# A change to a kernel

A Trainium2 kernel in Tile for eight cores. Each change is traced through the code before it is run; then its result is given, and at the end why.

## The inputs

From the reference program:

~~~python
kernel_name = 'mk_metaformer_d1_conv_nchw256_42d1e8'
~~~

The reference program's inputs, by name, type and shape, before any split over the cores:

~~~text
x: bfloat16 [4, 256, 64, 64]
L0_conv_wq: bfloat16 [64, 256]
L0_conv_bq: bfloat16 [64]
L0_conv_wk: bfloat16 [64, 256]
L0_conv_bk: bfloat16 [64]
L0_conv_wv: bfloat16 [256, 256]
L0_conv_bv: bfloat16 [256]
L0_ffn_attention_mask: bfloat16 [8, 1, 1, 4096]
L0_ffn_wr: bfloat16 [256, 1]
L0_ffn_br: bfloat16 [1]
L0_ffn_w1: bfloat16 [256, 1024]
L0_ffn_b1: bfloat16 [1024]
L0_ffn_w2: bfloat16 [1024, 256]
L0_ffn_b2: bfloat16 [256]
~~~

## The kernel

This version passes the check below. Lines that stand in the diff are not repeated here, as marked.

~~~python
from contextlib import ExitStack
import concourse.bass as bass
from concourse import mybir
from concourse.masks import make_identity
from concourse.libnrt import PhysicalAddress, get_dma_mask_from_physical, logical_to_physical_core_id
F32 = mybir.dt.float32
BF = mybir.dt.bfloat16
ALU = mybir.AluOpType
ACTF = mybir.ActivationFunctionType
AX = mybir.AxisListType
GROUPS = [list(range(8))]
NROUND = 6
KVW = 4 * 258 + 2 * 128
PE = mybir.EngineType.PE
DVE = mybir.EngineType.DVE
ACT = mybir.EngineType.Activation
POOL = mybir.EngineType.Pool
SP = mybir.EngineType.SP
def route(arm, rank):
    phys = logical_to_physical_core_id(arm.logical - arm.logical % 8 + rank, arm.node_id_4)
    pa = PhysicalAddress.from_phys(phys, node_id=arm.node_id_4)
    return dict(pid=pa.pnc, routing_id=pa.rid, dma_engine_mask=get_dma_mask_from_physical(int(arm) % 128, phys))
def arrivals(arm, senders):
    me = int(arm) % 128
    base = arm.logical - arm.logical % 8
    total = 0
    for r in senders:
        src = logical_to_physical_core_id(base + r, arm.node_id_4)
        total += bin(get_dma_mask_from_physical(src, me)).count("1")
    return total
def input_shard_spec():
# ... lines 32 to 38 stand in the diff
    wq, bq = ins["L0_conv_wq"], ins["L0_conv_bq"]
    wk = ins["L0_conv_wk"]
    wv, bv = ins["L0_conv_wv"], ins["L0_conv_bv"]
    wr, br = ins["L0_ffn_wr"], ins["L0_ffn_br"]
    w1, b1 = ins["L0_ffn_w1"], ins["L0_ffn_b1"]
    w2, b2 = ins["L0_ffn_w2"], ins["L0_ffn_b2"]
    pid_s = nc.sync.partition_id()
    pid_v = nc.vector.partition_id()
    half = pid_s % 2
    batch_v = pid_v // 2
    with ExitStack() as es:
        cp = es.enter_context(tc.sbuf_pool(name="const", bufs=1))
        wp = es.enter_context(tc.sbuf_pool(name="work", bufs=2))
        att = tc.sbuf_pool(name="att", bufs=1)
        at = att.__enter__()
        pre = tc.sbuf_pool(name="pre", bufs=1)
        pp = pre.__enter__()
        wvs = pp.tile([128, 2, 256], BF, name="wvs")
        nc.scalar.dma_start(out=wvs[:], in_=wv[:, :].rearrange("(t p) c -> p t c", p=128))
        wqk = pp.tile([128, 256], BF, name="wqk")
        nc.scalar.dma_start(out=wqk[0:64, :], in_=wk[:, :])
        nc.scalar.dma_start(out=wqk[64:128, :], in_=wq[:, :])
        xs = pp.tile([128, 2, 2048], BF, name="xs")
        for g in range(4):
            nc.sync.dma_start(
# ... lines 64 to 78 stand in the diff
        nc.sync.dma_start(out=w2s[:], in_=w2[:, :].rearrange("(t p) d -> p t d", p=128))
        b1s = cp.tile([128, 8], BF, name="b1s")
        nc.sync.dma_start(out=b1s[:], in_=b1[:].rearrange("(t p) -> p t", p=128), allow_slow_non_contiguous=True)
        b2s = cp.tile([128, 2], BF, name="b2s")
# ... lines 83 to 88 stand in the diff
        nc.gpsimd.memset(ones[:], 1.0)
        nhalf = cp.tile([128, 8], F32, name="nhalf")
        nc.gpsimd.memset(nhalf[:], -0.5)
        kvo = [at.tile([128, KVW], BF, name=f"kvo{g}") for g in range(4)]
        kvr = [at.tile([128, KVW], BF, name=f"kvr{g}") for g in range(4)]
        for g in range(4):
            nc.gpsimd.memset(kvo[g][:, 0:1032].rearrange("p (a b) -> p a b", b=258)[:, :, 256:258], 1.0)
        def v_of(mt):
            t = (kvo if mt < 16 else kvr)[(mt % 16) // 4]
            return t[:, (mt % 4) * 258 : (mt % 4) * 258 + 257]
        def k_of(pair):
            t = (kvo if pair < 8 else kvr)[(pair % 8) // 2]
            return t[:, 1032 + (pair % 2) * 128 : 1032 + (pair % 2) * 128 + 128]
        qT = cp.tile([128, 2048], BF, name="qT")
        xT = at.tile([128, 16, 256], F32, name="xT")
        uT = cp.tile([128, 2, 2048], BF, name="uT")
        baseT = cp.tile([128, 2, 2048], BF, name="baseT")
        uu = cp.tile([128, 16, 256], BF, name="uu")
# ... lines 107 to 237 stand in the diff
                for g in range(4):
# ... lines 239 to 275 stand in the diff
                (recv,) = cc.sems
# ... lines 277 to 307 stand in the diff
                nc.vector.tensor_scalar(
                    out=uu[:, ti, :], in0=tt[:, nt, :], scalar1=mv[:, nt, 0:1], scalar2=ve[:, nt : nt + 1],
# ... lines 310 to 355 stand in the diff
        alls = [ap_.tile([128, 2, 8, 512], BF, name=f"all{ch}") for ch in range(4)]
# ... lines 357 to 379 stand in the diff
                            py[dh][:], lhsT=w2s[:, ht, dh * 128 : (dh + 1) * 128], rhs=hT[:, ht, :],
                            start=(ht == 0), stop=(ht == 7),
                        )
                for ht in range(8):
                    ph = psf.tile([128, 512], F32, name="ph", bufs=2)
                    for h in range(2):
                        nc.tensor.matmul(
# ... lines 387 to 402 stand in the diff
                wq = cp.tile([128, NROUND, 32], F32, name="wq")
                nc.vector.tensor_scalar(
                    out=wq[:, 0, :].rearrange("p (a b) -> p a b", b=16), in0=every[:, bass.ds(batch_v * 2, 2), :],
                    scalar1=binv[:], scalar2=0.5, op0=ALU.mult, op1=ALU.add,
                )
                wn = cp.tile([128, 16], F32, name="wn")
                lo = lo0
                for r in range(NROUND):
                    cm = wp.tile([128, 15, 32], BF, name="cm")
                    nc.vector.scalar_tensor_tensor(
                        out=cm[:], in0=wq[:, r, :].unsqueeze(1).to_broadcast([128, 15, 32]), scalar=lo[:],
                        in1=grid[:].unsqueeze(2).to_broadcast([128, 15, 32]), op0=ALU.subtract, op1=ALU.is_gt,
                    )
                    cnt = wp.tile([128, 15], BF, name="cnt")
                    with nc.allow_low_precision(reason="counts up to 32 are exact"):
                        nc.vector.reduce_sum(cnt[:], cm[:], axis=AX.X)
                    yield
                    lo16 = wp.tile([128, 1], F32, name="lo16")
                    nc.vector.tensor_scalar(out=lo16[:], in0=lo[:], scalar1=16.0, scalar2=None, op0=ALU.mult)
                    if r + 1 < NROUND:
                        nc.vector.tensor_scalar(
                            out=wq[:, r + 1, :], in0=wq[:, r, :], scalar1=16.0, scalar2=None, op0=ALU.mult
                        )
                    else:
                        nc.vector.tensor_scalar(
                            out=wn[:], in0=wmine[:], scalar1=binv[:], scalar2=0.5, op0=ALU.mult, op1=ALU.add
                        )
# ... lines 430 to 436 stand in the diff
                    nc.vector.tensor_scalar(
                        out=ind[:], in0=pc[:], scalar1=2046.5, scalar2=lo16[:], op0=ALU.is_gt, op1=ALU.add, accum_out=lo2[:]
                    )
                    lo = lo2
# ... lines 441 to 460 stand in the diff
                        return
# ... lines 462 to 506 stand in the diff
~~~

## The check

Each version is built for the chip and then run in the instruction-level simulator with its race detector on. The run must end, and the outputs must be finite and agree with the reference within bounds. A version can fail by a data race, a semaphore race, a deadlock, NaN or inf, wrong values, a read of memory that it has not written, or a refusal by the build. The simulator fills memory that was never written with NaN and refuses most reads of bytes that still belong to an earlier tile. Tile gives a tile its slot at its first write; tiles of one tag take their slots in the order in which the code first writes them, while other ready work may be reordered; a deadlock over slots is found when the kernel is built. The race detector takes semaphore waits and drains, with what follows from them, as order. Queue order serves between TensorE's matmuls and transposes, except in the row-tile case below; on another engine it does not order a compute instruction's write after an earlier compute instruction's read, whatever the distance. It also counts as data races, when nothing orders them, two engines on one PSUM bank and 32-partition quadrant, reads included; two matmuls from different row tiles of one tiling mode into one bank and quadrant; and two Pool instructions in which different Q7 cores both read or both write the same 16 partitions, the cores being counted from each operand's start partition. A wait on an engine's compute instruction covers its earlier compute instructions. Most reads of SBUF or PSUM bytes last written under another tensor's name are refused, padding included.

## Change 1, to the kernel above

~~~diff
--- before.py
+++ after.py
@@ -32,7 +32,7 @@
     return {"x": (("core_a", "core_b"), None, None, None)}
 def kernel(tc, ins, outs):
     nc = tc.nc
-    with tc.manual_schedule(engines={PE}):
+    with tc.manual_schedule(engines={PE, DVE, ACT, POOL}):
         _kernel(tc, nc, ins, outs)
 def _kernel(tc, nc, ins, outs):
     x, out = ins["x"], outs[0]
@@ -64,15 +64,15 @@
                 out=xs[:, :, g * 512 : (g + 1) * 512].rearrange("p h (a b) -> p h a b", b=64),
                 in_=x[0].rearrange("(h p) a b -> p h a b", p=128)[:, :, bass.ds(half * 32 + g * 8, 8), :],
             )
+        bqd = cp.tile([128, 1], BF, name="bqd")
+        nc.sync.dma_start(out=bqd[0:64, :], in_=bq[:].unsqueeze(1))
+        nc.sync.dma_start(out=bqd[64:128, :], in_=bq[:].unsqueeze(1))
         bvb = cp.tile([128, 256], BF, name="bvb")
-        nc.scalar.dma_start(out=bvb[:], in_=bv[:].partition_broadcast(128))
-        bqd = cp.tile([128, 1], BF, name="bqd")
-        nc.scalar.dma_start(out=bqd[0:64, :], in_=bq[:].unsqueeze(1))
-        nc.scalar.dma_start(out=bqd[64:128, :], in_=bq[:].unsqueeze(1))
+        nc.sync.dma_start(out=bvb[:], in_=bv[:].partition_broadcast(128))
         wrb = cp.tile([128, 256], BF, name="wrb")
-        nc.scalar.dma_start(out=wrb[:], in_=wr[:, 0].partition_broadcast(128))
+        nc.sync.dma_start(out=wrb[:], in_=wr[:, 0].partition_broadcast(128))
         brb = cp.tile([128, 1], BF, name="brb")
-        nc.scalar.dma_start(out=brb[:], in_=br[:].partition_broadcast(128))
+        nc.sync.dma_start(out=brb[:], in_=br[:].partition_broadcast(128))
         w1s = cp.tile([128, 2, 1024], BF, name="w1s")
         nc.sync.dma_start(out=w1s[:], in_=w1[:, :].rearrange("(t p) h -> p t h", p=128))
         w2s = cp.tile([128, 8, 256], BF, name="w2s")
@@ -83,6 +83,8 @@
         nc.sync.dma_start(out=b2s[:], in_=b2[:].rearrange("(t p) -> p t", p=128), allow_slow_non_contiguous=True)
         warm = cp.tile([128, 512], BF, name="warm")
         nc.vector.memset(warm[:], 0.0)
+        warm2 = cp.tile([128, 1], BF, name="warm2")
+        nc.scalar.activation(out=warm2[:], in_=warm[:, 0:1], func=ACTF.Exp)
         ident = cp.tile([128, 128], BF, name="ident")
         make_identity(nc, ident[:])
         ones = cp.tile([128, 128], BF, name="ones")
@@ -107,131 +109,140 @@
         bb = cp.tile([128, 16, 256], BF, name="bb")
         wmine = cp.tile([128, 16], F32, name="wmine")
         yT = cp.tile([128, 2, 2048], BF, name="yT")
-        with (
-            tc.psum_pool(name="ps_a", bufs=1, reuse_waits="tile") as psa,
-            tc.manual_schedule(engines={PE, DVE, ACT, POOL}),
-        ):
-            for i in range(10):
-                pw = psa.tile([128, 512], F32, name="pw", tag="tr", bufs=2)
-                nc.tensor.matmul(pw[:], lhsT=warm[:, 0:128], rhs=warm[:], start=True, stop=True)
-            wb = cp.tile([128, 2, 384], BF, name="wb")
-            x2 = pp.tile([128, 2, 2048], BF, name="x2")
-            rstd = pp.tile([128, 16], F32, name="rstd")
-            pst = psa.tile([128, 16, 2], F32, name="pst")
-            def square(g):
-                sl = slice(g * 512, (g + 1) * 512)
-                nc.vector.tensor_tensor(out=x2[:, 0, sl], in0=xs[:, 0, sl], in1=xs[:, 0, sl], op=ALU.mult)
-                nc.scalar.activation(out=x2[:, 1, sl], in_=xs[:, 1, sl], func=ACTF.Square)
-            def sums(g):
-                for j in range(4 * g, 4 * g + 4):
-                    sj = slice(j * 128, (j + 1) * 128)
-                    for k, src in enumerate([xs, x2]):
-                        for h in range(2):
-                            nc.tensor.matmul(
-                                pst[:, j, k : k + 1], lhsT=src[:, h, sj], rhs=ones[:, 0:1],
-                                start=(j == 0 and k == 0 and h == 0), stop=(k == 1 and h == 1), skip_group_check=True,
-                            )
-            def scales(g2):
-                sl = slice(g2 * 8, g2 * 8 + 8)
-                t1 = wp.tile([128, 8], F32, name="t1")
-                nc.vector.tensor_scalar(out=t1[:], in0=pst[:, sl, 0], scalar1=1.0 / 256, scalar2=None, op0=ALU.mult)
-                nc.vector.tensor_tensor(out=t1[:], in0=t1[:], in1=t1[:], op=ALU.mult)
-                t2 = wp.tile([128, 8], F32, name="t2")
-                nc.vector.scalar_tensor_tensor(
-                    out=t2[:], in0=pst[:, sl, 1], scalar=1.0 / 256, in1=t1[:], op0=ALU.mult, op1=ALU.subtract
-                )
-                nc.vector.tensor_scalar(out=t2[:], in0=t2[:], scalar1=0.0, scalar2=1e-6, op0=ALU.max, op1=ALU.add)
-                nc.gpsimd.tensor_tensor(out=rstd[:, sl], in0=t2[:], in1=nhalf[:], op=ALU.pow)
-            rs = cp.tile([128, 3], F32, name="rs")
-            wc = pp.tile([128, 3, 256], BF, name="wc")
-            wsrc = [wvs[:, 0, :], wvs[:, 1, :], wqk[:]]
-            for i, src in enumerate(wsrc):
-                nc.vector.reduce_sum(rs[:, i : i + 1], src, axis=AX.X)
-            nc.vector.tensor_scalar(out=rs[:], in0=rs[:], scalar1=1.0 / 256, scalar2=None, op0=ALU.mult)
-            for i, src in enumerate(wsrc):
-                nc.vector.tensor_scalar(out=wc[:, i, :], in0=src, scalar1=rs[:, i : i + 1], scalar2=None, op0=ALU.subtract)
-            square(0)
-            for h in range(2):
-                pt = psa.tile([128, 384], BF, name="pt", tag="tr", bufs=2)
-                for i in range(3):
-                    nc.tensor.transpose(pt[:, i * 128 : (i + 1) * 128], wc[:, i, h * 128 : (h + 1) * 128], ident[:])
-                nc.vector.tensor_copy(out=wb[:, h, :], in_=pt[:])
-            def residual(g):
-                px = psa.tile([128, 1024], BF, name="px")
-                for j in range(4):
-                    for h in range(2):
-                        nc.tensor.transpose(
-                            px[:, (j * 2 + h) * 128 : (j * 2 + h + 1) * 128],
-                            xs[:, h, (g * 4 + j) * 128 : (g * 4 + j + 1) * 128], ident[:],
-                        )
-                nc.vector.tensor_tensor(
-                    out=xT[:, 4 * g : 4 * g + 4, :],
-                    in0=px[:].rearrange("p (a b) -> p a b", b=256),
-                    in1=bvb[:].unsqueeze(1).to_broadcast([128, 4, 256]),
-                    op=ALU.add,
-                )
-            def project(pr):
-                ps = psa.tile([128, 2, 512], F32, name="psx", bufs=2)
-                for j in range(2):
-                    sl = slice((pr * 2 + j) * 128, (pr * 2 + j + 1) * 128)
+        bank = es.enter_context(ExitStack())
+        low = bank.enter_context(tc.psum_pool(name="ps_low", bufs=1, reuse_waits="tile"))
+        upper = tc.psum_pool(name="ps_x", bufs=1, reuse_waits="tile")
+        psx = upper.__enter__()
+        turns = [0]
+        def bank_tile(shape, dt, name, at=None):
+            if at is None:
+                at = turns[0] % 3
+                turns[0] += 1
+            return low.tile(shape, dt, name=name, tag=f"b{at}")
+        for i in range(9):
+            pw = bank_tile([128, 512], F32, "pw")
+            nc.tensor.matmul(pw[:], lhsT=warm[:, 0:128], rhs=warm[:], start=True, stop=True)
+        wb = cp.tile([128, 2, 384], BF, name="wb")
+        x2 = pp.tile([128, 2, 2048], BF, name="x2")
+        rstd = pp.tile([128, 16], F32, name="rstd")
+        pst = bank_tile([128, 16, 2], F32, "pst", at=3)
+        def square(g):
+            sl = slice(g * 512, (g + 1) * 512)
+            nc.vector.tensor_tensor(out=x2[:, 0, sl], in0=xs[:, 0, sl], in1=xs[:, 0, sl], op=ALU.mult)
+            nc.scalar.activation(out=x2[:, 1, sl], in_=xs[:, 1, sl], func=ACTF.Square)
+        def sums(g):
+            for j in range(4 * g, 4 * g + 4):
+                sj = slice(j * 128, (j + 1) * 128)
+                for k, src in enumerate([xs, x2]):
                     for h in range(2):
                         nc.tensor.matmul(
-                            ps[:, j, 0:384], lhsT=xs[:, h, sl], rhs=wb[:, h, :], start=(h == 0), stop=(h == 1)
-                        )
-                return pr, ps
-            def evict(pr, ps):
-                r2 = rstd[:, pr * 2 : pr * 2 + 2]
-                kk = wp.tile([128, 2, 64], BF, name="kk")
-                nc.vector.tensor_tensor(
-                    out=kk[:], in0=ps[:, :, 256:320], in1=r2.unsqueeze(2).to_broadcast([128, 2, 64]), op=ALU.mult
-                )
-                qq = wp.tile([128, 2, 2, 64], BF, name="qq")
-                nc.vector.tensor_tensor(
-                    out=qq[:], in0=ps[:, :, 320:384].unsqueeze(2).to_broadcast([128, 2, 2, 64]),
-                    in1=r2.unsqueeze(2).unsqueeze(3).to_broadcast([128, 2, 2, 64]), op=ALU.mult,
-                )
+                            pst[:, j, k : k + 1], lhsT=src[:, h, sj], rhs=ones[:, 0:1],
+                            start=(j == 0 and k == 0 and h == 0), stop=(k == 1 and h == 1), skip_group_check=True,
+                        )
+        def scales(g):
+            sl = slice(g * 4, g * 4 + 4)
+            t0 = wp.tile([128, 4], F32, name="t0")
+            nc.vector.tensor_copy(out=t0[:], in_=pst[:, sl, 0])
+            t1 = wp.tile([128, 4], F32, name="t1")
+            nc.vector.tensor_tensor(out=t1[:], in0=t0[:], in1=t0[:], op=ALU.mult)
+            t2 = wp.tile([128, 4], F32, name="t2")
+            nc.vector.scalar_tensor_tensor(
+                out=t2[:], in0=pst[:, sl, 1], scalar=256.0, in1=t1[:], op0=ALU.mult, op1=ALU.subtract
+            )
+            nc.vector.tensor_scalar(out=t2[:], in0=t2[:], scalar1=0.0, scalar2=65536e-6, op0=ALU.max, op1=ALU.add)
+            nc.gpsimd.tensor_tensor(out=rstd[:, sl], in0=t2[:], in1=nhalf[:, 0:4], op=ALU.pow)
+        rs = cp.tile([128, 3], F32, name="rs")
+        wc = pp.tile([128, 3, 256], BF, name="wc")
+        wsrc = [wvs[:, 0, :], wvs[:, 1, :], wqk[:]]
+        for i, src in enumerate(wsrc):
+            nc.vector.reduce_sum(rs[:, i : i + 1], src, axis=AX.X)
+        nc.vector.tensor_scalar(out=rs[:], in0=rs[:], scalar1=1.0 / 256, scalar2=None, op0=ALU.mult)
+        for i, src in enumerate(wsrc):
+            nc.vector.tensor_scalar(
+                out=wc[:, i, :], in0=src, scalar1=rs[:, i : i + 1], scalar2=256.0, op0=ALU.subtract, op1=ALU.mult
+            )
+        square(0)
+        for h in range(2):
+            pt = bank_tile([128, 384], BF, "pt")
+            for i in range(3):
+                nc.tensor.transpose(pt[:, i * 128 : (i + 1) * 128], wc[:, i, h * 128 : (h + 1) * 128], ident[:])
+            nc.vector.tensor_copy(out=wb[:, h, :], in_=pt[:])
+        def residual(g):
+            px = bank_tile([128, 1024], BF, "px", at=g)
+            for j in range(4):
+                for h in range(2):
+                    nc.tensor.transpose(
+                        px[:, (j * 2 + h) * 128 : (j * 2 + h + 1) * 128],
+                        xs[:, h, (g * 4 + j) * 128 : (g * 4 + j + 1) * 128], ident[:],
+                    )
+            nc.vector.tensor_tensor(
+                out=xT[:, 4 * g : 4 * g + 4, :],
+                in0=px[:].rearrange("p (a b) -> p a b", b=256),
+                in1=bvb[:].unsqueeze(1).to_broadcast([128, 4, 256]),
+                op=ALU.add,
+            )
+        def project(pr):
+            ps = psx.tile([128, 2, 512], F32, name="psx", bufs=2)
+            for j in range(2):
+                sl = slice((pr * 2 + j) * 128, (pr * 2 + j + 1) * 128)
+                for h in range(2):
+                    nc.tensor.matmul(
+                        ps[:, j, 0:384], lhsT=xs[:, h, sl], rhs=wb[:, h, :], start=(h == 0), stop=(h == 1)
+                    )
+            return pr, ps
+        def evict(pr, ps):
+            r2 = rstd[:, pr * 2 : pr * 2 + 2]
+            kk = wp.tile([128, 2, 64], BF, name="kk")
+            nc.vector.tensor_tensor(
+                out=kk[:], in0=ps[:, :, 256:320], in1=r2.unsqueeze(2).to_broadcast([128, 2, 64]), op=ALU.mult
+            )
+            qq = wp.tile([128, 2, 2, 64], BF, name="qq")
+            nc.vector.tensor_tensor(
+                out=qq[:], in0=ps[:, :, 320:384].unsqueeze(2).to_broadcast([128, 2, 2, 64]),
+                in1=r2.unsqueeze(2).unsqueeze(3).to_broadcast([128, 2, 2, 64]), op=ALU.mult,
+            )
+            for j in range(2):
+                mt = pr * 2 + j
+                nc.scalar.activation(
+                    out=v_of(mt)[:, 0:256], in_=ps[:, j, 0:256], func=ACTF.Copy, scale=rstd[:, mt : mt + 1]
+                )
+            return kk, qq
+        def turn(g, kqs):
+            pk = bank_tile([128, 768], BF, "pk")
+            for i, (kk, qq) in enumerate(kqs):
+                nc.tensor.transpose(pk[:, i * 128 : (i + 1) * 128], kk[:].rearrange("p a b -> p (a b)"), ident[:])
                 for j in range(2):
-                    mt = pr * 2 + j
-                    nc.scalar.activation(
-                        out=v_of(mt)[:, 0:256], in_=ps[:, j, 0:256], func=ACTF.Copy, scale=rstd[:, mt : mt + 1]
-                    )
-                return kk, qq
-            def turn(g, kqs):
-                pk = psa.tile([128, 768], BF, name="pk", tag="tr", bufs=2)
-                for i, (kk, qq) in enumerate(kqs):
-                    nc.tensor.transpose(pk[:, i * 128 : (i + 1) * 128], kk[:].rearrange("p a b -> p (a b)"), ident[:])
-                    for j in range(2):
-                        nc.tensor.transpose(
-                            pk[:, 256 + (i * 2 + j) * 128 : 256 + (i * 2 + j + 1) * 128],
-                            qq[:, j].rearrange("p a b -> p (a b)"), ident[:],
-                        )
-                nc.vector.tensor_copy(out=kvo[g][:, 1032:1288], in_=pk[:, 0:256])
-                nc.scalar.activation(
-                    out=qT[:, g * 512 : (g + 1) * 512], in_=pk[:, 256:768], func=ACTF.Identity, bias=bqf[:], scale=1.0
-                )
-            sums(0)
-            square(1)
-            sums(1)
-            square(2)
-            square(3)
-            scales(0)
-            a = project(0)
-            b = project(1)
-            sums(2)
-            sums(3)
-            scales(1)
-            kqs = [evict(*a), evict(*b)]
-            bqf = cp.tile([128, 1], F32, name="bqf")
-            nc.vector.tensor_copy(out=bqf[:], in_=bqd[:])
-            for g in range(1, 4):
-                a = project(2 * g)
-                b = project(2 * g + 1)
-                turn(g - 1, kqs)
-                residual(g - 1)
-                kqs = [evict(*a), evict(*b)]
-            turn(3, kqs)
-            residual(3)
-        pre.__exit__(None, None, None)
+                    nc.tensor.transpose(
+                        pk[:, 256 + (i * 2 + j) * 128 : 256 + (i * 2 + j + 1) * 128],
+                        qq[:, j].rearrange("p a b -> p (a b)"), ident[:],
+                    )
+            nc.vector.tensor_copy(out=kvo[g][:, 1032:1288], in_=pk[:, 0:256])
+            nc.scalar.activation(
+                out=qT[:, g * 512 : (g + 1) * 512], in_=pk[:, 256:768], func=ACTF.Identity, bias=bqd[:], scale=1.0
+            )
+        sums(0)
+        scales(0)
+        pend = [project(0)]
+        square(1)
+        sums(1)
+        scales(1)
+        pend.append(project(1))
+        kqs = []
+        for p in range(2, 8):
+            kqs.append(evict(*pend.pop(0)))
+            if p < 4:
+                square(p)
+                sums(p)
+                scales(p)
+            pend.append(project(p))
+            if p >= 4 and p % 2 == 0:
+                turn(p // 2 - 2, kqs[:2])
+                kqs = kqs[2:]
+        for _ in range(2):
+            kqs.append(evict(*pend.pop(0)))
+        turn(2, kqs[:2])
+        turn(3, kqs[2:])
+        upper.__exit__(None, None, None)
         with tc.collective(replica_groups=GROUPS, shared_outs=[t[:] for t in kvr], sems=4, stream="kv") as cc:
             for arm in tc.SwitchCoreId([POOL], n=128):
                 rank = arm.logical % 8
@@ -239,37 +250,39 @@
                     cc.remote_dma(kvr[g][:], kvo[g][:], remote_sem=cc.sems[g], **route(arm, rank ^ 1))
                 for g in range(4):
                     cc.wait_inc(cc.sems[g], arrivals(arm, [rank ^ 1]), acquire=[kvr[g][:]])
+        def later_constants():
+            nc.gpsimd.iota(
+                jj[:], pattern=[[1, 15]], base=1, channel_multiplier=0, allow_small_or_imprecise_dtypes=True
+            )
+            nc.vector.tensor_copy(out=brf[:], in_=brb[:])
+            wsum = cp.tile([128, 1], F32, name="wsum")
+            nc.vector.reduce_sum(wsum[:], wrb[:], axis=AX.X)
+            nc.vector.tensor_scalar(out=wsum[:], in0=wsum[:], scalar1=1.0 / 256, scalar2=None, op0=ALU.mult)
+            nc.vector.tensor_scalar(out=wrc[:], in0=wrb[:], scalar1=wsum[:], scalar2=None, op0=ALU.subtract)
+            bnd = cp.tile([128, 1], F32, name="bnd")
+            nc.vector.tensor_tensor_reduce(
+                out=junk[:], in0=wrc[:], in1=wrc[:], scale=256.0, scalar=1e-30, op0=ALU.mult, op1=ALU.add,
+                accum_out=bnd[:],
+            )
+            nc.gpsimd.tensor_tensor(out=bnd[:], in0=bnd[:], in1=nhalf[:, 0:1], op=ALU.pow)
+            nc.vector.reciprocal(out=bnd[:], in_=bnd[:])
+            babs = cp.tile([128, 1], F32, name="babs")
+            nc.vector.tensor_scalar(out=babs[:], in0=brf[:], scalar1=-1.0, scalar2=None, op0=ALU.mult)
+            nc.vector.tensor_tensor(out=babs[:], in0=babs[:], in1=brf[:], op=ALU.max)
+            nc.vector.scalar_tensor_tensor(
+                out=bnd[:], in0=bnd[:], scalar=1.01, in1=babs[:], op0=ALU.mult, op1=ALU.add
+            )
+            nc.vector.reciprocal(out=binv[:], in_=bnd[:])
+            nc.vector.tensor_scalar(out=binv[:], in0=binv[:], scalar1=1.0 / 2.02, scalar2=None, op0=ALU.mult)
+            nc.vector.tensor_scalar(out=grid[:], in0=jj[:], scalar1=1.0 / 16, scalar2=None, op0=ALU.mult)
+            nc.vector.memset(lo0[:], 0.0)
         jj = cp.tile([128, 15], F32, name="jj")
-        nc.gpsimd.iota(jj[:], pattern=[[1, 15]], base=1, channel_multiplier=0, allow_small_or_imprecise_dtypes=True)
+        grid = cp.tile([128, 15], F32, name="grid")
         brf = cp.tile([128, 1], F32, name="brf")
-        nc.vector.tensor_copy(out=brf[:], in_=brb[:])
-        b1f = cp.tile([128, 8], F32, name="b1f")
-        nc.vector.tensor_copy(out=b1f[:], in_=b1s[:])
-        b2f = cp.tile([128, 2], F32, name="b2f")
-        nc.vector.tensor_copy(out=b2f[:], in_=b2s[:])
-        wsum = cp.tile([128, 1], F32, name="wsum")
-        nc.vector.reduce_sum(wsum[:], wrb[:], axis=AX.X)
-        nc.vector.tensor_scalar(out=wsum[:], in0=wsum[:], scalar1=1.0 / 256, scalar2=None, op0=ALU.mult)
         wrc = cp.tile([128, 256], F32, name="wrc")
-        nc.vector.tensor_scalar(out=wrc[:], in0=wrb[:], scalar1=wsum[:], scalar2=None, op0=ALU.subtract)
-        bnd = cp.tile([128, 1], F32, name="bnd")
         junk = cp.tile([128, 256], F32, name="junk")
-        nc.vector.tensor_tensor_reduce(
-            out=junk[:], in0=wrc[:], in1=wrc[:], scale=256.0, scalar=1e-30, op0=ALU.mult, op1=ALU.add, accum_out=bnd[:]
-        )
-        nc.gpsimd.tensor_tensor(out=bnd[:], in0=bnd[:], in1=nhalf[:, 0:1], op=ALU.pow)
-        nc.vector.reciprocal(out=bnd[:], in_=bnd[:])
-        babs = cp.tile([128, 1], F32, name="babs")
-        nc.vector.tensor_scalar(out=babs[:], in0=brf[:], scalar1=-1.0, scalar2=None, op0=ALU.mult)
-        nc.vector.tensor_tensor(out=babs[:], in0=babs[:], in1=brf[:], op=ALU.max)
-        nc.vector.scalar_tensor_tensor(out=bnd[:], in0=bnd[:], scalar=1.01, in1=babs[:], op0=ALU.mult, op1=ALU.add)
         binv = cp.tile([128, 1], F32, name="binv")
-        nc.vector.reciprocal(out=binv[:], in_=bnd[:])
-        nc.vector.tensor_scalar(out=binv[:], in0=binv[:], scalar1=1.0 / 2.02, scalar2=None, op0=ALU.mult)
-        grid = cp.tile([128, 15], F32, name="grid")
-        nc.vector.tensor_scalar(out=grid[:], in0=jj[:], scalar1=1.0 / 16, scalar2=None, op0=ALU.mult)
         lo0 = cp.tile([128, 1], F32, name="lo0")
-        nc.vector.memset(lo0[:], 0.0)
         every = cp.tile([128, 8, 16], F32, name="every")
         def exchange():
             with tc.collective(replica_groups=GROUPS, shared_outs=[every[:]], sems=1) as cc:
@@ -277,31 +290,43 @@
                 n = cc.remote_dma_broadcast_einops(every[:], wmine[:], remote_sem=recv, repeat="R p f -> S p R f")
                 cc.wait_inc(recv, n, acquire=[every[:]])
         def post(ch, acc):
+            last = ch == 3
             lr = wp.tile([128, 4], F32, name="lr")
             tt = at.tile([128, 4, 256], F32, name="tt", bufs=2)
             mv = wp.tile([128, 4, 2], F32, name="mv")
             dot = wp.tile([128, 4], F32, name="dot")
             pj = wp.tile([128, 4, 256], F32, name="pj", bufs=1)
+            ve = wp.tile([128, 4], F32, name="ve")
+            sl = slice(ch * 4, ch * 4 + 4)
+            def moments(nt):
+                bs = wp.tile([128, nc.vector.BN_STATS_DIM], F32, name="bs")
+                nc.vector.bn_stats(out=bs[:], in_=tt[:, nt, :])
+                nc.vector.bn_aggr(out=mv[:, nt, :], in_=bs[:])
+            def scale(a, b):
+                nc.vector.tensor_scalar(out=ve[:, a:b], in0=mv[:, a:b, 1], scalar1=1e-5, scalar2=None, op0=ALU.add)
+                nc.gpsimd.tensor_tensor(out=ve[:, a:b], in0=ve[:, a:b], in1=nhalf[:, a:b], op=ALU.pow)
             for nt in range(4):
                 nc.vector.reciprocal(out=lr[:, nt : nt + 1], in_=acc[nt][:, 256:257])
                 nc.vector.scalar_tensor_tensor(
                     out=tt[:, nt, :], in0=acc[nt][:, 0:256], scalar=lr[:, nt : nt + 1], in1=xT[:, ch * 4 + nt, :],
                     op0=ALU.mult, op1=ALU.add,
                 )
-            for nt in range(4):
-                nc.gpsimd.tensor_tensor(out=pj[:, nt, :], in0=tt[:, nt, :], in1=wrc[:], op=ALU.mult)
-            for nt in range(4):
-                bs = wp.tile([128, nc.vector.BN_STATS_DIM], F32, name="bs")
-                nc.vector.bn_stats(out=bs[:], in_=tt[:, nt, :])
-                nc.vector.bn_aggr(out=mv[:, nt, :], in_=bs[:])
-            ve = wp.tile([128, 4], F32, name="ve")
-            nc.vector.tensor_scalar(out=ve[:], in0=mv[:, :, 1], scalar1=1e-5, scalar2=None, op0=ALU.add)
-            nc.gpsimd.tensor_tensor(out=ve[:], in0=ve[:], in1=nhalf[:, 0:4], op=ALU.pow)
+                if last:
+                    nc.gpsimd.tensor_tensor(out=pj[:, nt, :], in0=tt[:, nt, :], in1=wrc[:], op=ALU.mult)
+                    moments(nt)
+                    if nt == 2:
+                        scale(0, 3)
+            if last:
+                scale(3, 4)
+            else:
+                for nt in range(4):
+                    nc.gpsimd.tensor_tensor(out=pj[:, nt, :], in0=tt[:, nt, :], in1=wrc[:], op=ALU.mult)
+                    moments(nt)
+                scale(0, 4)
             nc.vector.reduce_sum(dot[:], pj[:], axis=AX.X)
-            sl = slice(ch * 4, ch * 4 + 4)
             nc.vector.tensor_tensor(out=dot[:], in0=dot[:], in1=ve[:], op=ALU.mult)
             nc.vector.tensor_scalar(out=wmine[:, sl], in0=dot[:], scalar1=brf[:], scalar2=None, op0=ALU.add)
-            if ch == 3:
+            if last:
                 exchange()
             for nt in range(4):
                 ti = ch * 4 + nt
@@ -310,46 +335,52 @@
                     op0=ALU.subtract, op1=ALU.mult,
                 )
             nc.gpsimd.tensor_tensor(out=bb[:, sl, :], in0=uu[:, sl, :], in1=tt[:], op=ALU.add)
-        accpool = tc.psum_pool(name="ps_acc", bufs=1, reuse_waits="tile")
-        psc = accpool.__enter__()
-        with tc.psum_pool(name="ps_s", bufs=1, reuse_waits="tile") as pss:
-            acc = None
-            pend = None
-            def av(p):
-                ch, b, pt = p
-                nonlocal acc
-                if b == 0:
-                    acc = [psc.tile([128, 512], F32, name=f"acc{i}") for i in range(4)]
-                for j in range(4):
-                    mt = b * 4 + j
-                    for nt in range(4):
-                        nc.tensor.matmul(
-                            acc[nt][:, 0:257], lhsT=pt[:, j, nt * 128 : (nt + 1) * 128], rhs=v_of(mt),
-                            start=(mt == 0), stop=(mt == 31),
-                        )
-                if b == 7:
-                    with tc.manual_schedule(engines={PE, DVE, POOL}):
-                        post(ch, acc)
-            for ch in range(4):
-                for b in range(8):
-                    s = pss.tile([128, 4, 512], F32, name="s")
-                    qs = slice(ch * 512, (ch + 1) * 512)
-                    for pr in range(2):
-                        for u in range(2):
-                            nc.tensor.matmul(
-                                s[:, pr * 2 + u, :], lhsT=k_of(b * 2 + pr)[u * 64 : u * 64 + 64, :],
-                                rhs=qT[u * 64 : u * 64 + 64, qs], start=True, stop=True,
-                            )
-                    pt = wp.tile([128, 4, 512], BF, name="pexp", bufs=3)
-                    for pr in range(2):
-                        nc.scalar.activation(
-                            out=pt[:, pr * 2 : pr * 2 + 2, :], in_=s[:, pr * 2 : pr * 2 + 2, :], func=ACTF.Exp
-                        )
-                    if pend is not None:
-                        av(pend)
-                    pend = (ch, b, pt)
-            av(pend)
-        accpool.__exit__(None, None, None)
+        upper = tc.psum_pool(name="ps_s", bufs=1, reuse_waits="tile")
+        pss = upper.__enter__()
+        acc = None
+        def scores(ch, b):
+            s = pss.tile([128, 4, 512], F32, name="s")
+            qs = slice(ch * 512, (ch + 1) * 512)
+            for pr in range(2):
+                for u in range(2):
+                    nc.tensor.matmul(
+                        s[:, pr * 2 + u, :], lhsT=k_of(b * 2 + pr)[u * 64 : u * 64 + 64, :],
+                        rhs=qT[u * 64 : u * 64 + 64, qs], start=True, stop=True,
+                    )
+            pt = wp.tile([128, 4, 512], BF, name="pexp", bufs=3)
+            for pr in range(2):
+                nc.scalar.activation(
+                    out=pt[:, pr * 2 : pr * 2 + 2, :], in_=s[:, pr * 2 : pr * 2 + 2, :], func=ACTF.Exp
+                )
+            return ch, b, pt
+        def av(ch, b, pt):
+            nonlocal acc
+            if b == 0:
+                acc = [bank_tile([128, 512], F32, f"acc{i}", at=i) for i in range(4)]
+            order = [(j, nt) for j in range(4) for nt in range(4)]
+            if b in (0, 7):
+                order.sort(key=lambda o: o[1])
+            for j, nt in order:
+                mt = b * 4 + j
+                nc.tensor.matmul(
+                    acc[nt][:, 0:257], lhsT=pt[:, j, nt * 128 : (nt + 1) * 128], rhs=v_of(mt),
+                    start=(mt == 0), stop=(mt == 31),
+                )
+        todo = [(ch, b) for ch in range(4) for b in range(8)]
+        pend = scores(0, 0)
+        for g in range(4):
+            residual(g)
+        later_constants()
+        pre.__exit__(None, None, None)
+        for nxt in todo[1:] + [None]:
+            new = scores(*nxt) if nxt else None
+            if nxt is None:
+                upper.__exit__(None, None, None)
+            av(*pend)
+            if pend[1] == 7:
+                post(pend[0], acc)
+            pend = new
+        bank.close()
         att.__exit__(None, None, None)
         ap_ = es.enter_context(tc.sbuf_pool(name="gat", bufs=1))
         outv = out.rearrange("b (h p) y x -> b p h (y x)", p=128)
@@ -357,23 +388,24 @@
         mw = cp.tile([128, 16], BF, name="mw")
         gw = cp.tile([128, 2048], BF, name="gw")
         with (
-            tc.psum_pool(name="ps_g", bufs=1, reuse_waits="tile") as psg,
             tc.psum_pool(name="ps_f", bufs=1, reuse_waits="tile") as psf,
-            tc.manual_schedule(engines={PE, DVE}),
         ):
+            def flip(ch, src, dst, eng):
+                cs = slice(ch * 512, (ch + 1) * 512)
+                pu = psf.tile([128, 2, 512], BF, name="pu", bufs=2)
+                for nt in range(4):
+                    for h in range(2):
+                        nc.tensor.transpose(
+                            pu[:, h, nt * 128 : (nt + 1) * 128], src[:, ch * 4 + nt, h * 128 : (h + 1) * 128], ident[:]
+                        )
+                if eng is nc.scalar:
+                    nc.scalar.copy(out=dst[:, :, cs], in_=pu[:])
+                else:
+                    nc.vector.tensor_copy(out=dst[:, :, cs], in_=pu[:])
             def ffn(ch):
                 cs = slice(ch * 512, (ch + 1) * 512)
-                for src, dst in ((uu, uT), (bb, baseT)):
-                    pu = psf.tile([128, 2, 512], BF, name="pu", bufs=2)
-                    for nt in range(4):
-                        for h in range(2):
-                            nc.tensor.transpose(
-                                pu[:, h, nt * 128 : (nt + 1) * 128], src[:, ch * 4 + nt, h * 128 : (h + 1) * 128], ident[:]
-                            )
-                    nc.vector.tensor_copy(out=dst[:, :, cs], in_=pu[:])
-                yield
                 hT = wp.tile([128, 8, 512], BF, name="hT")
-                py = [psg.tile([128, 512], F32, name=f"py{dh}") for dh in range(2)]
+                py = [psf.tile([128, 512], F32, name=f"py{dh}") for dh in range(2)]
                 def back(ht):
                     for dh in range(2):
                         nc.tensor.matmul(
@@ -387,16 +419,20 @@
                             ph[:], lhsT=w1s[:, h, ht * 128 : (ht + 1) * 128], rhs=uT[:, h, cs], start=(h == 0), stop=(h == 1)
                         )
                     nc.scalar.activation(
-                        out=hT[:, ht, :], in_=ph[:], func=ACTF.Gelu_apprx_tanh, bias=b1f[:, ht : ht + 1], scale=1.0
-                    )
+                        out=hT[:, ht, :], in_=ph[:], func=ACTF.Gelu_apprx_tanh, bias=b1s[:, ht : ht + 1], scale=1.0
+                    )
+                    if ht == 4 and ch < 3:
+                        flip(ch + 1, uu, uT, nc.scalar)
                     if ht > 1:
                         back(ht - 2)
                     yield
+                if ch < 3:
+                    flip(ch + 1, bb, baseT, nc.vector)
                 back(6)
                 back(7)
                 for dh in range(2):
-                    nc.vector.tensor_scalar(
-                        out=yT[:, dh, cs], in0=py[dh][:], scalar1=b2f[:, dh : dh + 1], scalar2=None, op0=ALU.add
+                    nc.scalar.activation(
+                        out=yT[:, dh, cs], in_=py[dh][:], func=ACTF.Identity, bias=b2s[:, dh : dh + 1], scale=1.0
                     )
                 yield
             def threshold():
@@ -430,7 +466,7 @@
                         nc.vector.tensor_scalar(
                             out=wn[:], in0=wn[:], scalar1=16.0**NROUND, scalar2=None, op0=ALU.mult
                         )
-                    pc = psg.tile([128, 15], F32, name="pc")
+                    pc = psf.tile([128, 15], F32, name="pc")
                     nc.tensor.matmul(pc[:], lhsT=ones[:], rhs=cnt[:], start=True, stop=True)
                     ind = wp.tile([128, 15], F32, name="ind")
                     lo2 = wp.tile([128, 1], F32, name="lo2")
@@ -441,20 +477,19 @@
                 nc.vector.scalar_tensor_tensor(
                     out=mw[:], in0=wn[:], scalar=lo[:], in1=wmine[:], op0=ALU.is_gt, op1=ALU.mult
                 )
-            def gate(ch):
-                pg = psg.tile([128, 512], F32, name="pg")
+            def gated(ch):
+                cs = slice(ch * 512, (ch + 1) * 512)
+                pg = psf.tile([128, 512], F32, name="pg")
                 for nt in range(4):
                     ti = ch * 4 + nt
                     nc.tensor.matmul(
                         pg[:, nt * 128 : (nt + 1) * 128], lhsT=mw[:, ti : ti + 1].to_broadcast([128, 128]), rhs=ident[:],
                         start=True, stop=True,
                     )
-                nc.vector.tensor_copy(out=gw[:, ch * 512 : (ch + 1) * 512], in_=pg[:])
-            def zed(ch, dh):
-                cs = slice(ch * 512, (ch + 1) * 512)
-                z = alls[ch][:, dh, 0, :]
-                nc.vector.tensor_tensor(out=z, in0=yT[:, dh, cs], in1=gw[:, cs], op=ALU.mult)
-                nc.vector.tensor_tensor(out=z, in0=z, in1=baseT[:, dh, cs], op=ALU.add)
+                for dh in range(2):
+                    z = alls[ch][:, dh, 0, :]
+                    nc.vector.tensor_tensor(out=z, in0=yT[:, dh, cs], in1=pg[:], op=ALU.mult)
+                    nc.vector.tensor_tensor(out=z, in0=z, in1=baseT[:, dh, cs], op=ALU.add)
             def run(gen, n=99):
                 for _ in range(n):
                     if next(gen, 0) == 0:
@@ -462,45 +497,60 @@
             with tc.collective(
                 replica_groups=GROUPS, shared_outs=[a[:] for a in alls], sems=8
             ) as cc:
-                def ship(ch, dh):
+                seen = []
+                def ship(pieces):
                     for arm in tc.SwitchCoreId([POOL, SP], n=128):
                         rank = arm.logical % 8
-                        sem = cc.sems[ch * 2 + dh]
                         if rank:
-                            cc.remote_dma(alls[ch][:, dh, rank, :], alls[ch][:, dh, 0, :], remote_sem=sem, **route(arm, 0))
+                            for ch, dh in pieces:
+                                cc.remote_dma(
+                                    alls[ch][:, dh, rank, :], alls[ch][:, dh, 0, :], remote_sem=cc.sems[ch * 2 + dh],
+                                    **route(arm, 0),
+                                )
                             continue
-                        if ch == 0 and dh == 0:
+                        if not seen:
                             cc.wait_entry_barrier(synchronizes=[a[:] for a in alls])
-                        cc.wait_inc(sem, arrivals(arm, range(1, 8)), acquire=[alls[ch][:, dh, 1:8, :]])
-                        for b in range(4):
-                            nc.sync.dma_start(
-                                out=outv[b, :, dh, :].rearrange("p (a n) -> p a n", a=2)[:, :, ch * 512 : (ch + 1) * 512],
-                                in_=alls[ch][:, dh, 2 * b : 2 * b + 2, :],
+                        for ch, dh in pieces:
+                            ts = slice(ch * 512, (ch + 1) * 512)
+                            nc.sync.dma_start(out=outv[0, :, dh, ts], in_=alls[ch][:, dh, 0, :])
+                        for ch, dh in pieces:
+                            t1 = slice(2048 + ch * 512, 2048 + (ch + 1) * 512)
+                            ts = slice(ch * 512, (ch + 1) * 512)
+                            cc.wait_inc(
+                                cc.sems[ch * 2 + dh], arrivals(arm, range(1, 8)), acquire=[alls[ch][:, dh, 1:8, :]]
                             )
+                            nc.sync.dma_start(out=outv[0, :, dh, t1], in_=alls[ch][:, dh, 1, :])
+                            for b in range(1, 4):
+                                nc.sync.dma_start(
+                                    out=outv[b, :, dh, :].rearrange("p (a n) -> p a n", a=2)[:, :, ts],
+                                    in_=alls[ch][:, dh, 2 * b : 2 * b + 2, :],
+                                )
+                    seen.append(1)
+                flip(0, uu, uT, nc.scalar)
+                flip(0, bb, baseT, nc.vector)
                 th = threshold()
-                run(ffn(0))
+                f = ffn(0)
+                run(f, 6)
+                run(th, 1)
+                run(f, 2)
+                run(th, 1)
+                run(f)
                 f = ffn(1)
-                for _ in range(NROUND):
+                for _ in range(NROUND - 2):
                     run(f, 2)
                     run(th, 1)
                 run(f)
                 f = ffn(2)
-                run(f, 3)
+                run(f, 1)
                 run(th)
-                for c in range(2):
-                    gate(c)
-                    for dh in range(2):
-                        zed(c, dh)
-                        ship(c, dh)
+                gated(0)
+                gated(1)
+                ship([(0, 0), (0, 1), (1, 0), (1, 1)])
                 run(f)
                 f = ffn(3)
-                run(f, 1)
-                gate(2)
-                for dh in range(2):
-                    zed(2, dh)
-                    ship(2, dh)
-                gate(3)
+                run(f, 2)
+                gated(2)
+                ship([(2, 0), (2, 1)])
                 run(f)
-                for dh in range(2):
-                    zed(3, dh)
-                    ship(3, dh)
+                gated(3)
+                ship([(3, 0), (3, 1)])
~~~

### Trace

1. Hunks, in the diff's order:
- The whole kernel moves under `manual_schedule(engines={PE, DVE, ACT, POOL})`, so those four engines keep program order.
- The `bqd`, `bvb`, `wrb` and `brb` loads move from the scalar queue to sync.
- `warm2` is a new [128,1] tile written by an early Exp.
- The first phase drops pool `ps_a` for pool `ps_low` (tags b0..b3, one slot each) and pool `ps_x` (`psx`, two slots of two banks). `scales` now takes four tiles and keeps 65536 times the variance. The project/evict/turn loop is re-pipelined, and `bqd` becomes a bf16 bias.
- The constants move into `later_constants`, and `b1f` and `b2f` are gone.
- `post` interleaves its moments for the last chunk.
- Attention is split into `scores` and `av`, with accumulators in tags b0..b3, pool `ps_s` in the upper banks and a later exit of `pre`.
- The tail has one pool `ps_f`; `flip`, `gated` and a batched `ship` replace the earlier code.

2. PSUM space. `ps_low` has four tags of one bank. `pw` and `acc` are 512 fp32 = 2 KiB, `px` is 1024 bf16 = 2 KiB, and `pst` and `pk` are smaller. `psx` is [2,512] fp32 = two banks, times two slots. 4 + 4 = 8 banks, which fits. Later `s` is 8 KiB = four banks after `upper.__exit__`. In the tail, `pu` 2 + `py0`, `py1` 2 + `ph` 2 + `pc` 1 + `pg` 1 = 8.

3. Low tags. `turns` gives the nine `pw` tiles b0, b1, b2 three times over, `pt` b0 and b1, and the four `pk` b2, b0, b1, b2. `pst` holds b3 until `scales(3)`. The `px` tiles take b0..b3 after all turns, then `acc0..3` follow. Each successor is traced after the last reader of its predecessor, so no tag waits on something later.

4. Does the one `start` in `sums` still serve? It is at j=0, k=0, h=0 and clears the bits of all of b3; every other column's first matmul then finds its bit clear and overwrites, and h=1 adds. The Trainium skill's page "PSUM — Partial Sum Buffer" states exactly this per-column rule on trn2. `sums(1)` writes the bank that `scales(0)` reads, but it is the same tile, so the tracked dependency orders them.

5. Numbers in `scales`: `256.0 * pst[...,1] - t1` with t1 = sum squared equals 65536 times the variance, and the epsilon is `65536e-6`. The power therefore gives rstd/256, and `scalar2=256.0` in `wc` restores it. The values agree. The subtraction has one PSUM input only.

6. The slots of `kk` and `qq`. They come from `wp`, `bufs=2`, and the lines `kk = wp.tile([128, 2, 64], BF, name="kk")` and `qq = wp.tile(...)` give no other count. Each tag has two slots. Their last readers are the transposes in `turn`.

The removed loop called `turn(g - 1, kqs)` before the next two `evict` calls, so two slots sufficed. The new order by hand:
- Before the loop: `pend` = [project 0, project 1], filling both `psx` slots.
- p=2: `evict(0)` writes kk#0; project(2) takes project 0's slot.
- p=3: `evict(1)` writes kk#1; project(3) takes project 1's slot.
- p=4: `kqs.append(evict(*pend.pop(0)))` is evict(2) and writes kk#2. Then `pend.append(project(p))` is project(4). Only then comes `turn(p // 2 - 2, kqs[:2])`, which is turn(0) and reads kk#0 and kk#1.

7. Can evict(2) proceed? kk#2 is the third tile of a two-slot tag. Its first write, on VectorE, needs kk#0 released, and that release depends on turn(0)'s transposes of `kk[:]` on TensorE.

Can turn(0) run ahead? TensorE is in program order, so project(4) goes first. project(4) is the fifth `psx` tile with `bufs=2`; it needs the slot of project 2, whose readers are the evict(2) operations `in0=ps[:, :, 256:320]`, `in0=ps[:, :, 320:384]` and the two ScalarE copies. The VectorE reads include the blocked kk#2 write itself.

So kk#2 waits for turn(0), turn(0) stands behind project(4), and project(4) waits for evict(2). That is a closed cycle.

8. Might reordering open it? The outer `manual_schedule` holds PE and DVE in program order, so no scheduler freedom lifts turn(0) above project(4). `qq` repeats the shape: its third tile also needs turn(0). No other reader or early release of kk#0 is printed; `kqs` holds it until turn(0).

9. Remaining places.
- The bf16 `bqd`, `b1s` and `b2s` columns as ScalarE bias: the Trainium skill's page on ScalarE activation tables gives per-partition pointer bias with bf16 or fp32 operands, though it does not plainly fix the pointer's own dtype. Each column is 2-byte aligned. A small build risk remains.
- `pre` exits after all four `residual` calls, the last readers of `xs`.
- `later_constants` fills `wrc`, `binv`, `grid` and `lo0` before `post` or `threshold` reads them.
- `acc` of the next chunk waits for `post`'s VectorE reads, which precede it in the code.
- `ship`: `seen.append(1)` stands after the arm loop, so every rank-0 arm of the first call gets the entry barrier. Output slices cover rank 0, rank 1, then pairs 2b and 2b+1.
- Generators: six `run(th, 1)` calls in all, then `run(th)` ends the threshold. `baseT` and `uT` for chunk c+1 are flipped inside `ffn(c)`, ahead of use.

None of these yields a definite fault.

10. Weighing: the cycle of steps 6 and 7 holds on every schedule because it follows from slot counts and fixed queue orders. The bias dtype is only a possible refusal, unsupported by a stated rule. The forecast is a deadlock over the `kk` and `psx` slots at p=4, which the build should find before anything runs.

Verdict before the run: it deadlocks (chance of passing: 4 in 100).

### Result

The version deadlocked.

~~~text
concourse.bass_interp.DeadlockException: Deadlock detected!
Tile psx_361 (needed by I-362, InstMatmult from kernel.py::189) is waiting for a slot of tag 'psx' (without tag= or offset=, a tile's tag is its name) of pool 'ps_x' (bufs=2); all of that tag's slots are held by psx_313, psx_350.
Tile kk_355 (needed by I-356, InstTensorTensor from kernel.py::196) is waiting for a slot of tag 'kk' (without tag= or offset=, a tile's tag is its name) of pool 'work' (bufs=2); all of that tag's slots are held by kk_281, kk_318.
If the tiles on a line above must be live at the same time, raise bufs= for their tag or give some of them another tag.
Core 0, ins I-358, InstTensorTensor from kernel.py::200 deadlocked waiting for instruction I-356, InstTensorTensor from kernel.py::196 to start in instruction I-358
Core 0, ins I-359, InstActivation from kernel.py::206 deadlocked waiting for instruction I-356, InstTensorTensor from kernel.py::196 to complete in instruction I-359
Core 0, ins I-359, InstActivation from kernel.py::206 deadlocked waiting for instruction I-358, InstTensorTensor from kernel.py::200 to complete in instruction I-359
Core 0, ins I-360, InstActivation from kernel.py::206 deadlocked waiting for instruction I-356, InstTensorTensor from kernel.py::196 to complete in instruction I-360
Core 0, ins I-360, InstActivation from kernel.py::206 deadlocked waiting for instruction I-358, InstTensorTensor from kernel.py::200 to complete in instruction I-360
Core 0, ins I-360, InstActivation from kernel.py::206 deadlocked waiting for instruction I-359, InstActivation from kernel.py::206 to start in instruction I-360
Core 0, ins I-363, InstMatmult from kernel.py::189 deadlocked waiting for instruction I-362, InstMatmult from kernel.py::189 to start in instruction I-363
Core 0, ins I-364, InstMatmult from kernel.py::189 deadlocked waiting for instruction I-363, InstMatmult from kernel.py::189 to start in instruction I-364
[cut]
~~~

## Trying a fix

Steps 6 to 8 found this cycle: psx_361 is project(4), kk_355 is evict(2), and kk_281 and kk_318 await turn(0). Through turn(2), up to four pairs stand evicted but unturned, so `kk` and `qq` each need four slots; this keeps the new pipeline order.

~~~diff
--- before.py
+++ after.py
@@ -193,9 +193,9 @@
         def evict(pr, ps):
             r2 = rstd[:, pr * 2 : pr * 2 + 2]
-            kk = wp.tile([128, 2, 64], BF, name="kk")
+            kk = wp.tile([128, 2, 64], BF, name="kk", bufs=4)
             nc.vector.tensor_tensor(
                 out=kk[:], in0=ps[:, :, 256:320], in1=r2.unsqueeze(2).to_broadcast([128, 2, 64]), op=ALU.mult
             )
-            qq = wp.tile([128, 2, 2, 64], BF, name="qq")
+            qq = wp.tile([128, 2, 2, 64], BF, name="qq", bufs=4)
             nc.vector.tensor_tensor(
                 out=qq[:], in0=ps[:, :, 320:384].unsqueeze(2).to_broadcast([128, 2, 2, 64]),
~~~

evict(2) and evict(3) take fresh slots; evict(4) and evict(5) need turn(0), evict(6) and evict(7) need turn(1), and each of those turns comes earlier in the code. project(4) can then follow evict(2). The extra slots cost 1536 bytes per partition, which the printed tiles leave free. A hidden fault could remain in the bf16 bias columns, in PSUM pool reuse or in the batched `ship`; the printed order suggests none, so a pass is likely. Chance of passing: 77 in 100.

The patched version passed the check.

The run confirms that four slots each for `kk` and `qq` let the whole version pass; the patched version was not run on a chip. The patch cures the fault for the check, keeps the new order and gives up 1536 bytes per partition. "each need four slots" is too strong: by hand, with three, evict(7) waits only for turn(2), which TensorE reaches after project(7) without it. No run tried three, or either line alone.

## Why change 1 failed

A tile of a full tag waits for the last reader of the tile whose slot it takes. That reader may not stand, in a fixed queue, behind work that itself waits for the new tile. The rule comes from Tile's slot allocation and queue order. Before the change, `turn(g - 1, kqs)` was traced ahead of the next two `evict` calls, so two slots sufficed.

On a chip. The build stops while the instructions are being ordered, so no program exists and nothing reaches a chip.

The trace in hindsight. The forecast was right. Steps 6 and 7 decided it, and step 8 rightly ruled out a reordering that would open the cycle.

The bias dtype doubt in step 9 is settled for this check: the patched version keeps `bias=bqd[:]`, and it passed.

To carry over. When a software pipeline is re-timed under fixed queue orders, count for each tag how many tiles are live before each consumer that frees one is traced, and compare with `bufs`; where the count exceeds `bufs`, check whether that consumer stands behind an instruction that waits for the blocked producer.
